# Graph layer: edge attention, edge perceptron and node update with normalisation

A Trainium2 kernel in raw Bass, and a series of changes to it. Each change is traced through the code, then its result is given.

The kernel runs as a chain of phases, each a `Block` in which every engine has its own program and explicit semaphores carry the ordering that an engine's own queue does not give. Edges are sorted into 128-slot tiles by source window, with NT = 832 tiles handled in groups of G = 4 and in pairs of groups that alternate between two buffer slots. Within a group, one-hot matmuls gather or sum rows per window, and the window numbers are loaded into registers that select table columns. Attention contributions are scattered to `c.row_dram` by `weigh` and summed into `c.vals` by `collect`. `nodes1` and `nodes2` walk the NW = 49 node windows through `each_window`, with two slots for loads and stores and single buffers such as `res`, `mv` and `rstd` for the normalisation.

## The inputs

The reference program's inputs, by name, type and shape:

~~~text
x: float32 [6250, 128]
src: int32 [100000]
dst: int32 [100000]
edge_attr_2: float32 [100000, 2]
edge_attr_8: float32 [100000, 8]
L0_gnn_Wq: float32 [128, 128]
L0_gnn_bq: float32 [128]
L0_gnn_Wk: float32 [128, 128]
L0_gnn_bk: float32 [128]
L0_gnn_Wv: float32 [128, 128]
L0_gnn_bv: float32 [128]
L0_gnn_Wo: float32 [128, 128]
L0_gnn_bo: float32 [128]
L1_gnn_eW1: float32 [258, 128]
L1_gnn_eb1: float32 [128]
L1_gnn_eW2: float32 [128, 128]
L1_gnn_eb2: float32 [128]
L1_gnn_nW1: float32 [256, 128]
L1_gnn_nb1: float32 [128]
L1_gnn_nW2: float32 [128, 128]
L1_gnn_nb2: float32 [128]
~~~

## The kernel

This version passes the check below. Parts that the changes do not touch are left out, as marked.

~~~python
from contextlib import ExitStack
import concourse.bass as bass
from concourse import mybir
ALU = mybir.AluOpType
ACT = mybir.ActivationFunctionType
AX_X = mybir.AxisListType.X
F32 = mybir.dt.float32
BF16 = mybir.dt.bfloat16
I32 = mybir.dt.int32
P = 128
N = 6250
E = 100000
F = 128
H = 8
D = F // H
NW = -(-N // P)
NP = NW * P
LAST = N - (NW - 1) * P
EL = 125
ET = E // EL
G = 4
NT = -(-(E // P + NW) // (2 * G)) * 2 * G
SLOTS = NT * P
PAIRS = NT // (2 * G)
R = 16
C_ATTR, C_DST, C_SL, C_DL, C_ROW = 8, 10, 11, 12, 13
CW = 132
NOROW = float(1 << 20)
BIG = float(2 ** 100)
EPS = 1e-5
PG = 8
PB = ET // PG
EC = 10
RF = NT // 16
CF = 8
class Ctx:
    pass
def semaphores(nc, stack, names):
    return [stack.enter_context(nc.semaphore(n)) for n in names.split()]
class Epoch(ExitStack):
    def enter_context(self, context):
        got = super().enter_context(context)
        self.taken = [*self.taken, got] if hasattr(self, "taken") else [got]
        return got
def wait_count(eng, sem, count):
    if not isinstance(count, int) or count > 0:
        eng.wait_ge(sem, count)
def constants(c):
    nc, k = c.nc, c.stack
    sb = lambda n, s, d: k.enter_context(nc.sbuf_tensor(n, s, d))
# ... lines 51 to 60 left out
    with ExitStack() as t:
        ii = t.enter_context(nc.sbuf_tensor("iota_int", [P, P], I32))
# ... lines 63 to 78 left out
def project(c, a):
# ... lines 80 to 83 left out
    with ExitStack() as t:
        w = t.enter_context(nc.sbuf_tensor("w_qkv", [P, 3 * F], F32))
        bias = t.enter_context(nc.sbuf_tensor("b_qkv", [P, 3 * F], F32))
        xt = t.enter_context(nc.sbuf_tensor("xt", [P, 2, P], F32))
        kt = t.enter_context(nc.sbuf_tensor("k_rows", [P, 2, F], F32))
        ps = [t.enter_context(nc.psum_tensor(f"ps_qkv{b}", [P, 512], F32)) for b in range(2)]
# ... lines 90 to 96 left out
                def load(win, n, cols):
                    sp.dma_start(xt[:, n, 0:cols], a["xT"][:, bass.ds(win * P, cols)]).then_inc(s_x[n], 16)
                def store(win, n, use):
                    sp.wait_ge(s_q[n], 3 * use)
                    sp.dma_start(c.k_dram[bass.ds(win * P, P), :], kt[:, n, :]).then_inc(s_k[n], 16)
# ... lines 102 to 151 left out
        def _(dve):
            n = 0
            if scale is not None:
                dve.tensor_scalar(c.work[:, :], c.work[:, :], scale, None, ALU.mult).then_inc(s_rest, 1)
                dve.wait_ge(s_rest, 1)
                n = 1
            for j in range(3):
                dve.tensor_copy(c.tab[:, j, :], c.work[:, :]).then_inc(s_part, 1)
                if j < 2:
                    dve.wait_ge(s_part, j + 1)
                    dve.tensor_tensor(c.work[:, :], c.work[:, :], c.tab[:, j, :], ALU.subtract).then_inc(s_rest, 1)
                    dve.wait_ge(s_rest, n + j + 1)
SIDES = ("src", "dst")
# ... lines 165 to 172 left out
        def _(pool):
            for s in SIDES:
                pool.memset(e.ids[s][:, :], NW * P).then_inc(s_def, 1)
            pool.memset(e.attr[:, :], 0.0).then_inc(s_def, 1)
            pool.memset(e.mask[:, :], 0.0).then_inc(s_def, 1)
            pool.memset(e.rec[:, :, C_ROW:R], 0.0).then_inc(s_def, 1)
            pool.memset(c.rfill[:, :, :], 0.0).then_inc(s_zero, 1)
            pool.memset(c.fill[:, :, :], 0.0).then_inc(s_zero, 1)
            pool.wait_ge(s_zero, 2)
            pool.memset(c.rfill[:, :, C_SL:C_SL + 1], -1.0).then_inc(s_def, 1)
            pool.memset(c.rfill[:, :, C_ROW:C_ROW + 1], NOROW).then_inc(s_def, 1)
            pool.memset(c.fill[:, :, F:F + 1], -1.0).then_inc(s_def, 1)
        @block.sync
        def _(sp):
            sp.wait_ge(s_def, 8)
            for s in SIDES:
                sp.dma_start(e.ids[s][0:EL, :], a[s].rearrange("(p t) -> p t", p=EL)).then_inc(s_in, 16)
            sp.dma_start(e.attr[0:EL, :], a["edge_attr_2"].rearrange("(p t) c -> p (t c)", p=EL)).then_inc(s_in, 16)
            sp.dma_start(e.mask[0:EL, :], a["edge_attr_8"].rearrange("(p t) c -> p (t c)", p=EL)).then_inc(s_in, 16)
            for j in range(NT // RF):
                sp.dma_start(c.rec_dram[:, j * RF * R:(j + 1) * RF * R],
                             c.rfill[:, :, :].rearrange("p t r -> p (t r)")).then_inc(s_fill, 16)
            for j in range(NT // CF):
                sp.dma_start(c.row_dram[:, j * CF * CW:(j + 1) * CF * CW],
                             c.fill[:, :, :].rearrange("p t r -> p (t r)")).then_inc(s_fill, 16)
        @block.vector
        def _(dve):
            dve.wait_ge(s_in, 64)
            for n, s in enumerate(SIDES):
                dve.tensor_scalar(e.tmpi[:, n, :], e.ids[s][:, :], 7, None, ALU.arith_shift_right).then_inc(s_win, 1)
                dve.wait_ge(s_win, 2 * n + 1)
                dve.tensor_copy(e.hi[s][:, :], e.tmpi[:, n, :]).then_inc(s_win, 1)
                dve.wait_ge(s_win, 2 * n + 2)
                dve.tensor_scalar(e.tmpi[:, n, :], e.ids[s][:, :], P - 1, None, ALU.bitwise_and).then_inc(s_lane, 1)
                dve.wait_ge(s_lane, 2 * n + 1)
                col = C_SL if s == "src" else C_DL
                dve.tensor_copy(e.rec[:, :, col], e.tmpi[:, n, :]).then_inc(s_lane, 1)
            dve.tensor_copy(e.rec[:, :, C_DST], e.ids["dst"][:, :]).then_inc(s_rcopy, 1)
        @block.scalar
        def _(act):
            act.wait_ge(s_in, 64)
            act.activation(e.rec[:, :, 0:H], e.mask[:, :].rearrange("p (t h) -> p t h", h=H), ACT.Copy).then_inc(s_rcopy, 1)
            act.activation(e.rec[:, :, C_ATTR:C_ATTR + 2], e.attr[:, :].rearrange("p (t h) -> p t h", h=2),
                           ACT.Copy).then_inc(s_rcopy, 1)
# ... lines 217 to 219 left out
def count_windows(c, e):
# ... lines 221 to 225 left out
    with ExitStack() as t:
        sb = lambda n, s, d: t.enter_context(nc.sbuf_tensor(n, s, d))
# ... lines 228 to 239 left out
        ps_c = [t.enter_context(nc.psum_tensor(f"ps_count{n}", [P, 512], F32)) for n in range(2)]
        ps_e = t.enter_context(nc.psum_tensor("ps_ends", [P, 512], F32))
        ps_w = [t.enter_context(nc.psum_tensor(f"ps_win{n}", [P, 512], F32)) for n in range(4)]
        IT = ET // EC
        HT = NT // 2
        with nc.Block() as block:
            @block.gpsimd
            def _(pool):
                pool.memset(zero[:, :], 0.0).then_inc(s_z, 1)
                pool.memset(one[:, :], 1.0).then_inc(s_z, 1)
                pool.memset(endc[:, :], 1e9).then_inc(s_z, 1)
                pool.iota(tii[:, :], pattern=[[1, NT]], base=0, channel_multiplier=0).then_inc(s_io, 1)
                pool.wait_ge(s_io, 1)
                pool.tensor_copy(tio[:, :], tii[:, :]).then_inc(s_io, 1)
# ... lines 254 to 315 left out
def place_edges(c, e):
# ... lines 317 to 323 left out
    IT = ET // PG
    with ExitStack() as t:
        sb = lambda n, s, d: t.enter_context(nc.sbuf_tensor(n, s, d))
# ... lines 327 to 338 left out
        ps = {s: t.enter_context(nc.psum_tensor("ps_before_" + s, [P, 512], F32)) for s in SIDES}
# ... lines 340 to 414 left out
                            out[:, half, j, :], None, bounds_check=SLOTS - 1, oob_is_err=False).then_inc(s_sent[half], 16)
                with pool.Fori(0, IT // 2) as i:
                    for half in range(2):
                        send(2 * i + half, half)
                for half in range(2):
                    pool.wait_ge(s_sent[half], 16 * PG * (IT // 2))
def source_windows(eng, c, side, t0):
    return [eng.value_load(c.win[side][0:1, bass.ds(t0 + k, 1)], min_val=0, max_val=NW - 1) for k in range(G)]
def lane_onehot(dve, c, lanes, out):
    return dve.tensor_tensor(out, c.iota[:, :].unsqueeze(1).to_broadcast([P, G, P]),
                             lanes.unsqueeze(2).to_broadcast([P, G, P]), ALU.is_equal)
def load_records(c):
    nc = c.nc
    (s_r,) = semaphores(nc, c.sems, "records_in")
    with nc.Block() as block:
        @block.sync
        def _(sp):
            sp.dma_start(c.rec[:, :, :].rearrange("p t r -> p (t r)"), c.rec_dram[:, :]).then_inc(s_r, 16)
            sp.wait_ge(s_r, 16)
        @block.vector
        def _(dve):
            dve.memset(c.mtab[:, :], -1e30)
def score(c):
# ... lines 438 to 442 left out
    s_k = semaphores(nc, c.stack, "sc_k_in0 sc_k_in1")
    s_turn, s_init, s_isel = semaphores(nc, c.sems, "sc_gather_turn sc_init sc_sel_zeroed")
    with ExitStack() as t:
        sb = lambda n, s, d: t.enter_context(nc.sbuf_tensor(n, s, d))
# ... lines 447 to 458 left out
        psq = [t.enter_context(nc.psum_tensor(f"ps_q{b}", [P, 512], F32)) for b in range(2)]
        pst = t.enter_context(nc.psum_tensor("ps_oht", [P, 1024], BF16))
        psp = t.enter_context(nc.psum_tensor("ps_pt", [P, 1024], BF16))
        psm = [t.enter_context(nc.psum_tensor(f"ps_spread{b}", [P, 1024], F32)) for b in range(2)]
        with nc.Block() as block:
# ... lines 464 to 487 left out
            def _(dve):
# ... lines 489 to 509 left out
                    dve.tensor_copy(c.sc[:, bass.ds(g * G * H, G * H)], flat)
                    dve.wait_ge(s_hi, g + 1)
                    dve.tensor_tensor(rest[:, :], flat, parts[:, b, 0:G * H], ALU.subtract).then_inc(s_rest, 1)
                    dve.wait_ge(s_rest, g + 1)
                    dve.tensor_copy(parts[:, b, G * H:2 * G * H], rest[:, :]).then_inc(s_parts, 1)
                def back(g):
                    win = source_windows(dve, c, "src", g * G)
                    for k in range(G):
                        dve.wait_ge(s_mx, G * g + k + 1)
                        dve.tensor_reduce(red[:, k, :], psm[k % 2][:, :].rearrange("p (h e) -> p h e", h=H),
                                          AX_X, ALU.max).then_inc(s_red, 1)
                    for k in range(G):
                        dve.wait_ge(s_red, G * g + k + 1)
                        wait_count(dve, s_max, G * g + k)
                        m = c.mtab[:, bass.ds(win[k] * H, H)]
                        dve.tensor_tensor(m, m, red[:, k, :], ALU.max).then_inc(s_max, 1)
                def pair(i, last):
                    for b in range(2):
                        middle(2 * i + b, b, i + 1)
                    if not last:
                        for b in range(2):
                            front(2 * i + 2 + b, b)
                    for b in range(2):
                        back(2 * i + b)
# ... lines 534 to 550 left out
                def pair(i):
                    for b in range(2):
                        one_hots(2 * i + b, b)
                    for b in range(2):
                        split(2 * i + b, b)
# ... lines 556 to 559 left out
            def _(pe):
                pe.wait_ge(s_init, 2)
                def queries(g, b):
                    pe.wait_ge(s_oh, g + 1)
                    wait_count(pe, s_ohm, g)
                    for k in range(G):
                        ins = pe.transpose(pst[:, k * P:(k + 1) * P], oh[:, b, k, :], c.identb[:, :])
                    ins.then_inc(s_tr, 1)
                    win = source_windows(pe, c, "src", g * G)
                    pe.wait_ge(s_oht, g + 1)
                    wait_count(pe, s_prod, g - 1)
                    for k in range(G):
                        for j in range(3):
                            ins = pe.matmul(psq[b][:, k * F:(k + 1) * F], oht[:, b, k, :],
                                            c.tab[:, j, bass.ds(win[k] * F, F)], start=(j == 0), stop=(j == 2))
# ... lines 575 to 592 left out
                def pair(i):
                    for b in range(2):
                        queries(2 * i + b, b)
                    for b in range(2):
                        spread(2 * i + b, b)
# ... lines 598 to 600 left out
def split_maximum(c, mt):
    nc = c.nc
    s_hi, s_rest = semaphores(nc, c.sems, "max_hi max_rest")
    with ExitStack() as t:
        rest = t.enter_context(nc.sbuf_tensor("max_rests", [P, NW * H], F32))
        with nc.Block() as block:
            @block.vector
            def _(dve):
                dve.tensor_copy(mt[:, 0, :], c.mtab[:, :]).then_inc(s_hi, 1)
                dve.wait_ge(s_hi, 1)
                dve.tensor_tensor(rest[:, :], c.mtab[:, :], mt[:, 0, :], ALU.subtract).then_inc(s_rest, 1)
                dve.wait_ge(s_rest, 1)
                dve.tensor_copy(mt[:, 1, :], rest[:, :])
def exps(c):
# ... lines 615 to 619 left out
    with ExitStack() as t:
        sb = lambda n, s, d: t.enter_context(nc.sbuf_tensor(n, s, d))
# ... lines 622 to 630 left out
        pst = t.enter_context(nc.psum_tensor("ps_ex_oht", [P, 1024], BF16))
        psm = [t.enter_context(nc.psum_tensor(f"ps_ex_m{b}", [P, 512], F32)) for b in range(2)]
        psd = t.enter_context(nc.psum_tensor("ps_sums", [P, 512], F32))
        with nc.Block() as block:
            @block.gpsimd
            def _(pool):
                pool.memset(zero[:, :], 0.0).then_inc(s_z, 1)
# ... lines 638 to 661 left out
                def pair(i, last):
                    for b in range(2):
                        middle(2 * i + b, b)
                    for b in range(2):
                        split(2 * i + b, b)
                    if not last:
                        for b in range(2):
                            front(2 * i + 2 + b, b)
# ... lines 670 to 687 left out
                def pair(i):
                    for b in range(2):
                        turned(2 * i + b, b)
                    for b in range(2):
                        exp(2 * i + b, b)
# ... lines 693 to 696 left out
            def _(pe):
                pe.wait_ge(s_z, 1)
                pe.matmul(psd[:, 0:NW * H], c.ones[:, :], zero[:, 0:NW * H], start=True, stop=False)
                def maxima(g, b, win):
                    pe.wait_ge(s_oh, g + 1)
                    wait_count(pe, s_oht, g)
# ... lines 703 to 711 left out
                    ins.then_inc(s_m, 1)
                def sums(g, b, win):
                    pe.wait_ge(s_parts, g + 1)
                    for k in range(G):
                        for j in range(3):
                            ins = pe.matmul(psd[:, bass.ds(win[k] * H, H)], oh[:, b, k, :],
                                            parts[:, b, j, k * H:(k + 1) * H], start=False, stop=False,
                                            skip_group_check=True)
                    ins.then_inc(s_sum, 1)
                def pair(i):
                    wins = [source_windows(pe, c, "src", (2 * i + b) * G) for b in range(2)]
                    for b in range(2):
                        maxima(2 * i + b, b, wins[b])
                    for b in range(2):
                        sums(2 * i + b, b, wins[b])
                pair(0)
                with pe.Fori(1, PAIRS) as i:
                    pair(i)
                pe.matmul(psd[:, 0:NW * H], c.ones[:, :], zero[:, 0:NW * H], start=False, stop=True).then_inc(s_end, 1)
def normalise_values(c):
    nc = c.nc
# ... lines 733 to 735 left out
        def _(dve):
            dve.reciprocal(c.mtab[:, :], c.dtab[:, :]).then_inc(s_rec, 1)
            dve.wait_ge(s_rec, 1)
            dve.tensor_tensor(c.work[:, :].rearrange("p (j d) -> p j d", d=D),
                              c.vals[:, :].rearrange("p (j d) -> p j d", d=D),
                              c.mtab[:, :].unsqueeze(2).to_broadcast([P, NW * H, D]), ALU.mult)
def weigh(c):
    nc = c.nc
    names = "we_onehot we_turned we_onehot_t we_v we_index we_contrib we_lane"
    (s_oh, s_tr, s_oht, s_v, s_idx, s_con, s_lane) = semaphores(nc, c.sems, names)
    s_sent = semaphores(nc, c.stack, "we_sent0 we_sent1")
    s_turn, s_pad = semaphores(nc, c.sems, "we_scatter_turn we_padded")
    with ExitStack() as t:
        sb = lambda n, s, d: t.enter_context(nc.sbuf_tensor(n, s, d))
        oh = sb("we_oh", [P, 2, G, P], BF16)
        oht = sb("we_oht", [P, 2, G, P], BF16)
        idx = sb("we_idx", [P, 2, G], I32)
        con = sb("we_rows", [P, 2, G, CW], F32)
        pst = t.enter_context(nc.psum_tensor("ps_we_oht", [P, 1024], BF16))
        psv = [t.enter_context(nc.psum_tensor(f"ps_v{b}", [P, 512], F32)) for b in range(2)]
        with nc.Block() as block:
            @block.gpsimd
            def _(pool):
# ... lines 759 to 761 left out
                    pool.wait_ge(s_idx, g + 1)
                    pool.sem_inc(s_turn, 1)
                    for k in range(G):
                        pool.indirect_dma_start(c.row_rows, bass.IndirectOffsetOnAxis(ap=idx[:, b, k:k + 1], axis=0),
                                                con[:, b, k, :], None, bounds_check=SLOTS - 1, oob_is_err=False
                                                ).then_inc(s_sent[b], 16)
                pool.wait_ge(s_pad, 1)
                with pool.Fori(0, PAIRS) as i:
                    for b in range(2):
                        scatter(2 * i + b, b)
                for b in range(2):
                    pool.wait_ge(s_sent[b], 16 * G * PAIRS)
            @block.vector
            def _(dve):
                dve.memset(con[:, :, :, F + 1:CW], 0.0).then_inc(s_pad, 1)
                def front(g, b):
                    wait_count(dve, s_tr, g - 1)
                    lane_onehot(dve, c, c.rec[:, bass.ds(g * G, G), C_SL], oh[:, b]).then_inc(s_oh, 1)
                def middle(g, b):
                    wait_count(dve, s_sent[b], 8 * G * (g - b))
                    rec = c.rec[:, bass.ds(g * G, G), :]
                    dve.tensor_copy(idx[:, b, :], rec[:, :, C_ROW]).then_inc(s_idx, 1)
                    dve.tensor_copy(con[:, b, :, F], rec[:, :, C_DL]).then_inc(s_lane, 1)
                    dve.wait_ge(s_v, g + 1)
                    ex = c.sc[:, bass.ds(g * G * H, G * H)].rearrange("p (k h) -> p k h", h=H)
# ... lines 787 to 789 left out
                def pair(i, last):
                    for b in range(2):
                        middle(2 * i + b, b)
                        if not last:
                            front(2 * i + 2 + b, b)
# ... lines 795 to 801 left out
            def _(act):
                def turned(g, b):
                    act.wait_ge(s_tr, g + 1)
                    wait_count(act, s_v, g - 1)
                    act.activation(oht[:, b].rearrange("p k n -> p (k n)"), pst[:, 0:G * P], ACT.Copy).then_inc(s_oht, 1)
                for b in range(2):
                    turned(b, b)
                with act.Fori(1, PAIRS) as i:
                    for b in range(2):
                        turned(2 * i + b, b)
            @block.tensor
            def _(pe):
                def values(g, b):
                    win = source_windows(pe, c, "src", g * G)
                    pe.wait_ge(s_oh, g + 1)
                    wait_count(pe, s_oht, g)
                    for k in range(G):
                        ins = pe.transpose(pst[:, k * P:(k + 1) * P], oh[:, b, k, :], c.identb[:, :])
                    ins.then_inc(s_tr, 1)
                    pe.wait_ge(s_oht, g + 1)
# ... lines 822 to 832 left out
CB = 4
def collect(c):
# ... lines 835 to 837 left out
    with ExitStack() as t:
        sb = lambda n, s, d: t.enter_context(nc.sbuf_tensor(n, s, d))
        cin = sb("co_rows", [P, CB, G, CW], F32)
        oh = sb("co_oh", [P, 2, G, P], F32)
        ps = [t.enter_context(nc.psum_tensor(f"ps_co{b}", [P, 512], F32)) for b in range(2)]
        IT = NT // (G * CB)
        with nc.Block() as block:
            @block.sync
            def _(sp):
                def load(g, r):
                    wait_count(sp, s_mm, g - CB + 1)
                    sp.dma_start(cin[:, r].rearrange("p k c -> p (k c)"),
                                 c.row_dram[:, bass.ds(g * G * CW, G * CW)]).then_inc(s_in[r], 16)
                for r in range(CB):
                    load(r, r)
                with sp.Fori(1, IT) as i:
                    for r in range(CB):
                        load(CB * i + r, r)
            @block.vector
            def _(dve):
                dve.memset(c.vals[:, :], 0.0).then_inc(s_add, 1)
                def front(g, r, use):
                    dve.wait_ge(s_in[r], 16 * use)
                    wait_count(dve, s_mm, g - 1)
                    lane_onehot(dve, c, cin[:, r, :, F], oh[:, r % 2]).then_inc(s_oh, 1)
                def back(g, r):
                    win = source_windows(dve, c, "dst", g * G)
                    dve.wait_ge(s_mm, g + 1)
                    for k in range(G):
                        dve.wait_ge(s_add, G * g + k + 1)
                        acc = c.vals[:, bass.ds(win[k] * P, P)]
                        dve.tensor_tensor(acc, acc, ps[r % 2][:, k * P:(k + 1) * P], ALU.add).then_inc(s_add, 1)
                def lot(i, last):
# ... lines 871 to 880 left out
            def _(pe):
                def sums(g, r):
                    pe.wait_ge(s_oh, g + 1)
                    wait_count(pe, s_add, G * (g - 1) + 1)
# ... lines 885 to 890 left out
                with pe.Fori(1, IT) as i:
                    for r in range(CB):
                        sums(CB * i + r, r)
def each_window(eng, body):
    for b in range(2):
        body(b, b, 1)
    with eng.Fori(1, NW // 2) as i:
        for b in range(2):
            body(2 * i + b, b, i + 1)
    body(NW - 1, 0, NW // 2 + 1)
def row_vector(v, n):
    return v.rearrange("(o n) -> o n", o=1).to_broadcast([P, n])
def nodes1(c, a):
    nc = c.nc
    names = ("n1_weights n1_acc n1_o n1_res n1_sum n1_stats n1_moments n1_std n1_rstd n1_shift n1_x1 n1_turn n1_x1t "
             "n1_ab n1_a n1_b n1_act_turn n1_x1tab n1_dve_turn n1_set")
    (s_w, s_acc, s_o, s_res, s_sum, s_st, s_mv, s_std, s_rstd, s_shift, s_x1, s_tr, s_x1t, s_ab, s_a, s_b, s_turn,
     s_x1tab, s_dturn, s_set) = semaphores(nc, c.sems, names)
    s_x = semaphores(nc, c.sems, "n1_x0 n1_x1in")
    s_bo = semaphores(nc, c.sems, "n1_b_out0 n1_b_out1")
    s_xo = semaphores(nc, c.sems, "n1_x1_out0 n1_x1_out1")
    with ExitStack() as t:
        sb = lambda n, s, d: t.enter_context(nc.sbuf_tensor(n, s, d))
        wo = sb("w_o", [P, F], F32)
# ... lines 915 to 926 left out
        x1t = sb("n1_x1ts", [P, 2, P], F32)
        bt = sb("n1_bts", [P, 2, F], F32)
        pso = [t.enter_context(nc.psum_tensor(f"ps_o{b}", [P, 512], F32)) for b in range(2)]
        psx = [t.enter_context(nc.psum_tensor(f"ps_x{b}", [P, 512], F32)) for b in range(2)]
        psab = [t.enter_context(nc.psum_tensor(f"ps_ab{b}", [P, 512], F32)) for b in range(2)]
        with nc.Block() as block:
            @block.gpsimd
            def _(pool):
                pool.memset(eps[:, :], EPS).then_inc(s_set, 1)
                pool.memset(xr[:, :, :], 0.0).then_inc(s_set, 1)
            @block.sync
            def _(sp):
                sp.dma_start(wo[:, :], a["WoT"]).then_inc(s_w, 16)
                sp.dma_start(bo[:, :], row_vector(a["bo"], F)).then_inc(s_w, 16)
                sp.dma_start(w1[:, 0:F], a["eW1"][0:F, :]).then_inc(s_w, 16)
                sp.dma_start(w1[:, F:2 * F], a["eW1"][F:2 * F, :]).then_inc(s_w, 16)
                sp.dma_start(b1[:, :], row_vector(a["eb1"], F)).then_inc(s_w, 16)
                def load(w, b, use):
                    wait_count(sp, s_res, w - 1)
                    rows = LAST if isinstance(w, int) and w == NW - 1 else P
                    sp.dma_start(xr[0:rows, b, :], a["x"][bass.ds(w * P, rows), :]).then_inc(s_x[b], 16)
                def store(w, b, use):
                    sp.wait_ge(s_x1, w + 1)
                    sp.dma_start(c.x1_dram[bass.ds(w * P, P), :], x1[:, b, :]).then_inc(s_xo[b], 16)
                    sp.wait_ge(s_b, w + 1)
                    sp.dma_start(c.b_dram[bass.ds(w * P, P), :], bt[:, b, :]).then_inc(s_bo[b], 16)
                sp.wait_ge(s_set, 2)
                load(0, 0, 1)
                load(1, 1, 1)
                with sp.Fori(0, NW // 2 - 1) as i:
                    for b in range(2):
                        store(2 * i + b, b, 0)
                        load(2 * i + 2 + b, b, 0)
# ... lines 960 to 962 left out
                store(NW - 1, 0, 0)
                for b in range(2):
                    sp.wait_ge(s_xo[b], 16 * (NW // 2 + 1 - b))
                    sp.wait_ge(s_bo[b], 16 * (NW // 2 + 1 - b))
            @block.scalar
            def _(act):
                act.wait_ge(s_set, 2)
                def window(w, b, use):
                    wait_count(act, s_o, w - 1)
                    act.sem_inc(s_turn, 1)
                    act.activation(accs[:, b, :], c.vals[:, bass.ds(w * P, P)], ACT.Copy).then_inc(s_acc, 1)
                    act.wait_ge(s_mv, w + 1)
                    wait_count(act, s_rstd, w)
                    act.activation(std[:, :], mv[:, 1:2], ACT.Sqrt, bias=eps[:, 0:1]).then_inc(s_std, 1)
                    act.wait_ge(s_tr, w + 1)
                    wait_count(act, s_ab, w - 1)
                    act.activation(x1t[:, b, :], psx[b][:, 0:P], ACT.Copy).then_inc(s_x1t, 1)
                    act.wait_ge(s_x1t, w + 1)
                    act.sem_inc(s_turn, 1)
                    act.activation(c.x1t[:, bass.ds(w * P, P)], x1t[:, b, :], ACT.Copy).then_inc(s_x1tab, 1)
                each_window(act, window)
            @block.tensor
            def _(pe):
                pe.wait_ge(s_w, 80)
                def window(w, b, use):
                    pe.wait_ge(s_acc, w + 1)
                    wait_count(pe, s_res, w - 1)
                    pe.matmul(pso[b][:, 0:F], accs[:, b, :], wo[:, :], start=True, stop=True).then_inc(s_o, 1)
                    pe.wait_ge(s_x1, w + 1)
                    wait_count(pe, s_x1t, w - 1)
                    pe.transpose(psx[b][:, 0:P], x1[:, b, :], c.ident[:, :]).then_inc(s_tr, 1)
                    pe.wait_ge(s_x1t, w + 1)
                    wait_count(pe, s_b, w - 1)
                    pe.matmul(psab[b][:, 0:2 * F], x1t[:, b, :], w1[:, :], start=True, stop=True).then_inc(s_ab, 1)
                each_window(pe, window)
            @block.vector
            def _(dve):
                dve.wait_ge(s_w, 80)
                def window(w, b, use):
                    dve.wait_ge(s_x[b], 16 * use)
                    dve.wait_ge(s_o, w + 1)
                    dve.tensor_tensor(res[:, :], pso[b][:, 0:F], xr[:, b, :], ALU.add).then_inc(s_res, 1)
                    dve.wait_ge(s_res, w + 1)
                    dve.tensor_tensor(res[:, :], res[:, :], bo[:, :], ALU.add).then_inc(s_sum, 1)
                    dve.wait_ge(s_sum, w + 1)
                    normalise(dve, c, w, res, stats, mv, std, rstd, (s_st, s_mv, s_std, s_rstd, s_dturn))
                    wait_count(dve, s_xo[b], 16 * (use - 1))
# ... lines 1010 to 1017 left out
def normalise(dve, c, w, res, stats, mv, std, rstd, sems):
    s_st, s_mv, s_std, s_rstd, s_turn = sems
    dve.bn_stats(stats[:, :], res[:, :]).then_inc(s_st, 1)
    dve.wait_ge(s_st, w + 1)
    dve.sem_inc(s_turn, 1)
    dve.bn_aggr(mv[:, :], stats[:, :]).then_inc(s_mv, 1)
    dve.wait_ge(s_std, w + 1)
    dve.reciprocal(rstd[:, :], std[:, :]).then_inc(s_rstd, 1)
    dve.wait_ge(s_rstd, w + 1)
def edges(c, a):
    nc = c.nc
# ... lines 1029 to 1032 left out
    s_b = semaphores(nc, c.stack, "ed_b_in0 ed_b_in1")
    (s_turn,) = semaphores(nc, c.sems, "ed_gather_turn")
    with ExitStack() as t:
        sb = lambda n, s, d: t.enter_context(nc.sbuf_tensor(n, s, d))
# ... lines 1037 to 1049 left out
        pst = t.enter_context(nc.psum_tensor("ps_ed_oht", [P, 1024], BF16))
        psa = t.enter_context(nc.psum_tensor("ps_ed_att", [P, 512], F32))
        psz = [t.enter_context(nc.psum_tensor(f"ps_z{b}", [P, 512], F32)) for b in range(2)]
        pso = [t.enter_context(nc.psum_tensor(f"ps_ed_o{b}", [P, 512], F32)) for b in range(2)]
        pss = [t.enter_context(nc.psum_tensor(f"ps_ed_s{b}", [P, 512], F32)) for b in range(2)]
        with nc.Block() as block:
            @block.sync
            def _(sp):
                sp.dma_start(w2[:, :], a["eW2"]).then_inc(s_w, 16)
                sp.dma_start(b2[:, :], row_vector(a["eb2"], F)).then_inc(s_w, 16)
                sp.wait_ge(s_selz, 1)
                for k in range(G):
                    sp.dma_start(wc[2 * k:2 * k + 2, k, :], a["eW1"][2 * F:2 * F + 2, :]).then_inc(s_w, 16)
# ... lines 1063 to 1080 left out
            def _(dve):
                dve.wait_ge(s_sel, 1)
                dve.wait_ge(s_w, 16 * (G + 2))
                dve.memset(c.vals[:, :], 0.0).then_inc(s_add, 1)
                def front(g, b):
# ... lines 1086 to 1091 left out
                def middle(g, b):
                    dve.wait_ge(s_o, g + 1)
                    wait_count(dve, s_f, g - 1)
                    dve.tensor_tensor(ob[:, b, :].rearrange("p (k f) -> p k f", k=G),
                                      pso[b][:, :].rearrange("p (k f) -> p k f", k=G),
                                      b2[:, :].unsqueeze(1).to_broadcast([P, G, F]), ALU.add).then_inc(s_ob, 1)
                    wait_count(dve, s_sum, g - 1)
                    dve.tensor_copy(ohf[:, b].rearrange("p k n -> p (k n)"),
                                    oh[:, b].rearrange("p k n -> p (k n)")).then_inc(s_ohf, 1)
                def back(g, b):
                    win = source_windows(dve, c, "src", g * G)
                    dve.wait_ge(s_sum, g + 1)
                    for k in range(G):
                        dve.wait_ge(s_add, G * g + k + 1)
                        acc = c.vals[:, bass.ds(win[k] * P, P)]
                        dve.tensor_tensor(acc, acc, pss[b][:, k * P:(k + 1) * P], ALU.add).then_inc(s_add, 1)
                def pair(i, last):
                    for b in range(2):
                        middle(2 * i + b, b)
                    if not last:
                        for b in range(2):
                            dve.wait_ge(s_ohf, 2 * i + b + 1)
                            front(2 * i + 2 + b, b)
                    for b in range(2):
                        back(2 * i + b, b)
# ... lines 1117 to 1123 left out
            def _(act):
# ... lines 1125 to 1130 left out
                def hidden(g, b):
                    act.wait_ge(s_z, g + 1)
                    wait_count(act, s_o, g - 1)
                    act.activation(h[:, b, :], psz[b][:, :], ACT.Silu).then_inc(s_h, 1)
                def feature(g, b):
                    act.wait_ge(s_ob, g + 1)
                    wait_count(act, s_sum, g - 1)
                    act.activation(ef[:, b].rearrange("p k f -> p (k f)"), ob[:, b, :], ACT.Silu).then_inc(s_f, 1)
                def pair(i):
                    for b in range(2):
                        turned(2 * i + b, b)
                    for b in range(2):
                        hidden(2 * i + b, b)
                    for b in range(2):
                        feature(2 * i + b, b)
                pair(0)
                with act.Fori(1, PAIRS) as i:
                    pair(i)
            @block.tensor
            def _(pe):
                pe.wait_ge(s_w, 16 * (G + 2))
                def inputs(g, b, use):
                    win = source_windows(pe, c, "src", g * G)
                    pe.wait_ge(s_oh, g + 1)
                    wait_count(pe, s_oht, g)
                    for k in range(G):
                        ins = pe.transpose(pst[:, k * P:(k + 1) * P], oh[:, b, k, :], c.identb[:, :])
                    ins.then_inc(s_tr, 1)
                    pe.wait_ge(s_at, g + 1)
# ... lines 1160 to 1173 left out
                def second(g, b):
                    pe.wait_ge(s_h, g + 1)
                    wait_count(pe, s_ob, g - 1)
                    for k in range(G):
                        ins = pe.matmul(pso[b][:, k * F:(k + 1) * F], h[:, b, k * P:(k + 1) * P], w2[:, :],
                                        start=True, stop=True)
                    ins.then_inc(s_o, 1)
                def sums(g, b):
                    pe.wait_ge(s_f, g + 1)
                    pe.wait_ge(s_ohf, g + 1)
                    wait_count(pe, s_add, G * (g - 1) + 1)
                    for k in range(G):
                        ins = pe.matmul(pss[b][:, k * P:(k + 1) * P], ef[:, b, k, :], ohf[:, b, k, :],
                                        start=True, stop=True)
                    ins.then_inc(s_sum, 1)
                def pair(i):
                    for b in range(2):
                        inputs(2 * i + b, b, i + 1)
                    for b in range(2):
                        second(2 * i + b, b)
                    for b in range(2):
                        sums(2 * i + b, b)
                pair(0)
                with pe.Fori(1, PAIRS) as i:
                    pair(i)
def nodes2(c, a, out):
    nc = c.nc
    names = "n2_weights n2_pre n2_hid n2_o n2_res n2_sum n2_stats n2_moments n2_std n2_rstd n2_y n2_turn n2_set"
    (s_w, s_pre, s_hid, s_o, s_res, s_sum, s_st, s_mv, s_std, s_rstd, s_y, s_dturn, s_set) = semaphores(nc, c.sems, names)
    s_x = semaphores(nc, c.sems, "n2_x0 n2_x1")
    s_out = semaphores(nc, c.sems, "n2_out0 n2_out1")
    with ExitStack() as t:
        sb = lambda n, s, d: t.enter_context(nc.sbuf_tensor(n, s, d))
        wx = sb("w_nx", [P, F], F32)
        wa = sb("w_na", [P, F], F32)
# ... lines 1209 to 1217 left out
        rstd = sb("n2_rstds", [P, 1], F32)
        eps = sb("n2_eps", [P, 1], F32)
        y = sb("n2_ys", [P, 2, F], F32)
        psh = [t.enter_context(nc.psum_tensor(f"ps_h{b}", [P, 512], F32)) for b in range(2)]
        pso = [t.enter_context(nc.psum_tensor(f"ps_n2o{b}", [P, 512], F32)) for b in range(2)]
        with nc.Block() as block:
            @block.gpsimd
            def _(pool):
                pool.memset(eps[:, :], EPS).then_inc(s_set, 1)
                pool.memset(xr[:, :, :], 0.0).then_inc(s_set, 1)
            @block.sync
            def _(sp):
                sp.dma_start(wx[:, :], a["nW1"][0:F, :]).then_inc(s_w, 16)
                sp.dma_start(wa[:, :], a["nW1"][F:2 * F, :]).then_inc(s_w, 16)
                sp.dma_start(w2[:, :], a["nW2"]).then_inc(s_w, 16)
                sp.dma_start(b1[:, :], a["nb1"].rearrange("(n o) -> n o", o=1)).then_inc(s_w, 16)
                sp.dma_start(b2[:, :], row_vector(a["nb2"], F)).then_inc(s_w, 16)
                def load(w, b):
                    wait_count(sp, s_res, w - 1)
                    sp.dma_start(xr[:, b, :], c.x1_dram[bass.ds(w * P, P), :]).then_inc(s_x[b], 16)
                def store(w, b, rows=P):
                    sp.wait_ge(s_y, w + 1)
                    sp.dma_start(out[bass.ds(w * P, rows), :], y[0:rows, b, :]).then_inc(s_out[b], 16)
                sp.wait_ge(s_set, 2)
                load(0, 0)
                load(1, 1)
                with sp.Fori(0, NW // 2 - 1) as i:
                    for b in range(2):
                        store(2 * i + b, b)
                        load(2 * i + 2 + b, b)
# ... lines 1248 to 1254 left out
            def _(pe):
                pe.wait_ge(s_w, 80)
                def window(w, b, use):
                    wait_count(pe, s_hid, w - 1)
                    cols = bass.ds(w * P, P)
                    pe.matmul(psh[b][:, 0:P], wx[:, :], c.x1t[:, cols], start=True, stop=False)
                    pe.matmul(psh[b][:, 0:P], wa[:, :], c.vals[:, cols], start=False, stop=True).then_inc(s_pre, 1)
                    pe.wait_ge(s_hid, w + 1)
                    wait_count(pe, s_res, w - 1)
                    pe.matmul(pso[b][:, 0:F], hid[:, b, :], w2[:, :], start=True, stop=True).then_inc(s_o, 1)
                each_window(pe, window)
            @block.scalar
            def _(act):
                act.wait_ge(s_w, 80)
                act.wait_ge(s_set, 2)
                def window(w, b, use):
                    act.wait_ge(s_pre, w + 1)
                    wait_count(act, s_o, w - 1)
                    act.activation(hid[:, b, :], psh[b][:, 0:P], ACT.Silu, bias=b1[:, 0:1]).then_inc(s_hid, 1)
                    act.wait_ge(s_mv, w + 1)
                    wait_count(act, s_rstd, w)
                    act.activation(std[:, :], mv[:, 1:2], ACT.Sqrt, bias=eps[:, 0:1]).then_inc(s_std, 1)
                each_window(act, window)
            @block.vector
            def _(dve):
                dve.wait_ge(s_w, 80)
                def window(w, b, use):
                    dve.wait_ge(s_x[b], 16 * use)
                    dve.wait_ge(s_o, w + 1)
                    wait_count(dve, s_y, w)
                    dve.tensor_tensor(res[:, :], pso[b][:, 0:F], xr[:, b, :], ALU.add).then_inc(s_res, 1)
                    dve.wait_ge(s_res, w + 1)
                    dve.tensor_tensor(res[:, :], res[:, :], b2[:, :], ALU.add).then_inc(s_sum, 1)
                    dve.wait_ge(s_sum, w + 1)
                    normalise(dve, c, w, res, stats, mv, std, rstd, (s_st, s_mv, s_std, s_rstd, s_dturn))
                    wait_count(dve, s_out[b], 16 * (use - 1))
                    dve.tensor_scalar(y[:, b, :], res[:, :], mv[:, 0:1], rstd[:, 0:1], ALU.subtract,
                                      ALU.mult).then_inc(s_y, 1)
                each_window(dve, window)
def clear_semaphores(c, sems):
# ... lines 1295 to 1297 left out
        def _(pool):
            for s in sems:
                pool.sem_clear(s)
def program(nc, a, out, upto="all", dbg=None):
    with ExitStack() as stack:
        c = Ctx()
        c.nc, c.stack = nc, stack
        dram = lambda n, s: nc.dram_tensor(n, s, F32, kind="Internal").ap()
        c.k_dram = dram("k_rows_dram", [NP, F])
        c.b_dram = dram("b_rows_dram", [NP, F])
        c.x1_dram = dram("x1_rows_dram", [NP, F])
        c.rec_dram = dram("records_dram", [P, NT * R])
        c.rec_rows = c.rec_dram.rearrange("p (t r) -> (p t) r", r=R)
        c.row_dram = dram("contributions_dram", [P, NT * CW])
        c.row_rows = c.row_dram.rearrange("p (t r) -> (p t) r", r=CW)
        sb = lambda st, n, s, d: st.enter_context(nc.sbuf_tensor(n, s, d))
        with Epoch() as c.sems:
            constants(c)
            c.work = sb(stack, "work", [P, NP], F32)
            c.vals = sb(stack, "vals", [P, NP], F32)
            c.tab = sb(stack, "tab", [P, 3, NP], BF16)
            project(c, a)
# ... lines 1320 to 1358 left out
def kernel(**inputs):
# ... lines 1360 to 1368 left out
    for name, v in given.items():
        v = np.ascontiguousarray(v)
        arrays[f"in_{name}_dram"] = v
        a[name] = nc.dram_tensor(f"in_{name}_dram", v.shape, mybir.dt.from_np(v.dtype), kind="ExternalInput").ap()
    out = nc.dram_tensor("out_dram", (N, F), F32, kind="ExternalOutput").ap()
# ... lines 1374 to 1377 left out
~~~

## The check

Each version is built for the chip and then run in the instruction-level simulator with its race detector on. The run must end, and the outputs must be finite and agree with the reference within bounds. A version can fail by a data race (a PSUM bank conflict among them), a semaphore race, a deadlock, NaN or inf, wrong values, a read of memory that it has not written, or a refusal by the build. The simulator fills memory that was never written with NaN and refuses most reads of bytes that still belong to an earlier tile.

## Change 1, to the kernel above

~~~diff
--- before.py
+++ after.py
@@ -1281,7 +1281,6 @@
                 def window(w, b, use):
                     dve.wait_ge(s_x[b], 16 * use)
                     dve.wait_ge(s_o, w + 1)
-                    wait_count(dve, s_y, w)
                     dve.tensor_tensor(res[:, :], pso[b][:, 0:F], xr[:, b, :], ALU.add).then_inc(s_res, 1)
                     dve.wait_ge(s_res, w + 1)
                     dve.tensor_tensor(res[:, :], res[:, :], b2[:, :], ALU.add).then_inc(s_sum, 1)
~~~

In `nodes2`, the vector engine's `window` no longer waits on `s_y` before the `tensor_tensor` that adds `pso[b]` and `xr` into `res`. Two things are to be checked: whether the previous window's `tensor_scalar` has finished reading `res` before that `tensor_tensor` overwrites it, and whether the remaining waits order that same `tensor_scalar`'s reads of `mv` and `rstd` before `normalise` rewrites them.

Window 0 ends with the `tensor_scalar` that reads `res[:, :]` and, on completion, raises `s_y` to 1. `res` has no slot index, so window 1's first `tensor_tensor` writes the same bytes. Two waits now stand before it. `s_x[1] >= 16` comes from `load(1, 1)`, issued ahead of every store. `s_o >= 2` comes from a matmul behind `pe.wait_ge(s_hid, w + 1)`, and the scalar engine reaches the `Silu` that raises `s_hid` to 2 after `s_mv >= 1`, which is window 0's `bn_aggr`.

The vector engine's own last wait, `s_rstd >= 1`, reaches back to `reciprocal`. The `tensor_scalar` comes after both. The Trainium skill, "VectorE: DVE Perf Modes", calls the drain between vector instructions a start gap and no data fence, so adjacency gives no order, and the write to `res` races with that read.

`mv` is rewritten by `bn_aggr` after waits for `s_res`, `s_sum` and `s_st` at 2. All are raised by instructions behind the `tensor_scalar` in a strict FIFO, and `reciprocal` rewrites `rstd` later still. Those reads are ordered; `res` alone is exposed.

Verdict: it fails with a data race.

Result: the version failed with a data race.

~~~text
RaceCondition: Single-core race (core 0)
WRITE(n2_ress) without proper synchronization with prior op READ(n2_ress) which is DVE instruction #11402, but this WRITE is only synchronized with DVE instructions through #11401.
Prior Instruction I-7481 : DVE TensorScalarPtr wait:S[n2_rstd]>=1 out=[dt.float32@n2_ys_set:[[256, 128], [1, 128]]] in=[dt.float32@n2_ress_set:[[128, 128], [1, 128]], dt.float32@n2_mvs_set:[[2, 128], [1, 1]], dt.float32@n2_rstds_set:[[1, 128], [1, 1]]] op0=AluOpType.subtract reverse0=False op1=AluOpType.mult reverse1=False apply_transpose=False is_tensor_scalar_addr=False is_scalar_tensor_tensor=False is_tensor_tensor_scan=False negate_second_output=False  update:S[n2_y]++1
[cut]
~~~

## Change 2, to the kernel above

~~~diff
--- before.py
+++ after.py
@@ -744,7 +744,7 @@
     names = "we_onehot we_turned we_onehot_t we_v we_index we_contrib we_lane"
     (s_oh, s_tr, s_oht, s_v, s_idx, s_con, s_lane) = semaphores(nc, c.sems, names)
     s_sent = semaphores(nc, c.stack, "we_sent0 we_sent1")
-    s_turn, s_pad = semaphores(nc, c.sems, "we_scatter_turn we_padded")
+    (s_turn,) = semaphores(nc, c.sems, "we_scatter_turn")
     with ExitStack() as t:
         sb = lambda n, s, d: t.enter_context(nc.sbuf_tensor(n, s, d))
         oh = sb("we_oh", [P, 2, G, P], BF16)
@@ -765,7 +765,6 @@
                         pool.indirect_dma_start(c.row_rows, bass.IndirectOffsetOnAxis(ap=idx[:, b, k:k + 1], axis=0),
                                                 con[:, b, k, :], None, bounds_check=SLOTS - 1, oob_is_err=False
                                                 ).then_inc(s_sent[b], 16)
-                pool.wait_ge(s_pad, 1)
                 with pool.Fori(0, PAIRS) as i:
                     for b in range(2):
                         scatter(2 * i + b, b)
@@ -773,7 +772,7 @@
                     pool.wait_ge(s_sent[b], 16 * G * PAIRS)
             @block.vector
             def _(dve):
-                dve.memset(con[:, :, :, F + 1:CW], 0.0).then_inc(s_pad, 1)
+                dve.memset(con[:, :, :, F:CW], 0.0)
                 def front(g, b):
                     wait_count(dve, s_tr, g - 1)
                     lane_onehot(dve, c, c.rec[:, bass.ds(g * G, G), C_SL], oh[:, b]).then_inc(s_oh, 1)
@@ -903,9 +902,9 @@
 def nodes1(c, a):
     nc = c.nc
     names = ("n1_weights n1_acc n1_o n1_res n1_sum n1_stats n1_moments n1_std n1_rstd n1_shift n1_x1 n1_turn n1_x1t "
-             "n1_ab n1_a n1_b n1_act_turn n1_x1tab n1_dve_turn n1_set")
+             "n1_ab n1_a n1_b n1_act_turn n1_x1tab n1_dve_turn")
     (s_w, s_acc, s_o, s_res, s_sum, s_st, s_mv, s_std, s_rstd, s_shift, s_x1, s_tr, s_x1t, s_ab, s_a, s_b, s_turn,
-     s_x1tab, s_dturn, s_set) = semaphores(nc, c.sems, names)
+     s_x1tab, s_dturn) = semaphores(nc, c.sems, names)
     s_x = semaphores(nc, c.sems, "n1_x0 n1_x1in")
     s_bo = semaphores(nc, c.sems, "n1_b_out0 n1_b_out1")
     s_xo = semaphores(nc, c.sems, "n1_x1_out0 n1_x1_out1")
@@ -930,10 +929,6 @@
         psx = [t.enter_context(nc.psum_tensor(f"ps_x{b}", [P, 512], F32)) for b in range(2)]
         psab = [t.enter_context(nc.psum_tensor(f"ps_ab{b}", [P, 512], F32)) for b in range(2)]
         with nc.Block() as block:
-            @block.gpsimd
-            def _(pool):
-                pool.memset(eps[:, :], EPS).then_inc(s_set, 1)
-                pool.memset(xr[:, :, :], 0.0).then_inc(s_set, 1)
             @block.sync
             def _(sp):
                 sp.dma_start(wo[:, :], a["WoT"]).then_inc(s_w, 16)
@@ -950,7 +945,6 @@
                     sp.dma_start(c.x1_dram[bass.ds(w * P, P), :], x1[:, b, :]).then_inc(s_xo[b], 16)
                     sp.wait_ge(s_b, w + 1)
                     sp.dma_start(c.b_dram[bass.ds(w * P, P), :], bt[:, b, :]).then_inc(s_bo[b], 16)
-                sp.wait_ge(s_set, 2)
                 load(0, 0, 1)
                 load(1, 1, 1)
                 with sp.Fori(0, NW // 2 - 1) as i:
@@ -966,7 +960,6 @@
                     sp.wait_ge(s_bo[b], 16 * (NW // 2 + 1 - b))
             @block.scalar
             def _(act):
-                act.wait_ge(s_set, 2)
                 def window(w, b, use):
                     wait_count(act, s_o, w - 1)
                     act.sem_inc(s_turn, 1)
@@ -997,6 +990,8 @@
                 each_window(pe, window)
             @block.vector
             def _(dve):
+                dve.memset(eps[:, :], EPS)
+                dve.memset(xr[:, :, :], 0.0)
                 dve.wait_ge(s_w, 80)
                 def window(w, b, use):
                     dve.wait_ge(s_x[b], 16 * use)
@@ -1198,8 +1193,8 @@
                     pair(i)
 def nodes2(c, a, out):
     nc = c.nc
-    names = "n2_weights n2_pre n2_hid n2_o n2_res n2_sum n2_stats n2_moments n2_std n2_rstd n2_y n2_turn n2_set"
-    (s_w, s_pre, s_hid, s_o, s_res, s_sum, s_st, s_mv, s_std, s_rstd, s_y, s_dturn, s_set) = semaphores(nc, c.sems, names)
+    names = "n2_weights n2_pre n2_hid n2_o n2_res n2_sum n2_stats n2_moments n2_std n2_rstd n2_y n2_turn"
+    (s_w, s_pre, s_hid, s_o, s_res, s_sum, s_st, s_mv, s_std, s_rstd, s_y, s_dturn) = semaphores(nc, c.sems, names)
     s_x = semaphores(nc, c.sems, "n2_x0 n2_x1")
     s_out = semaphores(nc, c.sems, "n2_out0 n2_out1")
     with ExitStack() as t:
@@ -1221,10 +1216,6 @@
         psh = [t.enter_context(nc.psum_tensor(f"ps_h{b}", [P, 512], F32)) for b in range(2)]
         pso = [t.enter_context(nc.psum_tensor(f"ps_n2o{b}", [P, 512], F32)) for b in range(2)]
         with nc.Block() as block:
-            @block.gpsimd
-            def _(pool):
-                pool.memset(eps[:, :], EPS).then_inc(s_set, 1)
-                pool.memset(xr[:, :, :], 0.0).then_inc(s_set, 1)
             @block.sync
             def _(sp):
                 sp.dma_start(wx[:, :], a["nW1"][0:F, :]).then_inc(s_w, 16)
@@ -1238,7 +1229,6 @@
                 def store(w, b, rows=P):
                     sp.wait_ge(s_y, w + 1)
                     sp.dma_start(out[bass.ds(w * P, rows), :], y[0:rows, b, :]).then_inc(s_out[b], 16)
-                sp.wait_ge(s_set, 2)
                 load(0, 0)
                 load(1, 1)
                 with sp.Fori(0, NW // 2 - 1) as i:
@@ -1266,7 +1256,6 @@
             @block.scalar
             def _(act):
                 act.wait_ge(s_w, 80)
-                act.wait_ge(s_set, 2)
                 def window(w, b, use):
                     act.wait_ge(s_pre, w + 1)
                     wait_count(act, s_o, w - 1)
@@ -1277,11 +1266,11 @@
                 each_window(act, window)
             @block.vector
             def _(dve):
+                dve.memset(eps[:, :], EPS)
                 dve.wait_ge(s_w, 80)
                 def window(w, b, use):
                     dve.wait_ge(s_x[b], 16 * use)
                     dve.wait_ge(s_o, w + 1)
-                    wait_count(dve, s_y, w)
                     dve.tensor_tensor(res[:, :], pso[b][:, 0:F], xr[:, b, :], ALU.add).then_inc(s_res, 1)
                     dve.wait_ge(s_res, w + 1)
                     dve.tensor_tensor(res[:, :], res[:, :], b2[:, :], ALU.add).then_inc(s_sum, 1)
~~~

The setup memsets of `weigh`, `nodes1` and `nodes2` run on the vector engine without semaphores, `con`'s now covering column `F`; `nodes2`'s `xr` memset and `s_y` wait go. Two things are to be checked: whether `con`'s memset is ordered before the `tensor_copy` into column `F` and the scatter, and whether `nodes1`'s memset of `xr` is ordered before the `load` DMAs into it.

`dve.memset(con[:, :, :, F:CW], 0.0)` writes columns 128 to 131 of both slots and increments nothing. `middle(0, 0)` then writes column 128 of slot 0 with `dve.tensor_copy(con[:, b, :, F], rec[:, :, C_DL])`. Ahead of that copy, `wait_count(dve, s_sent[b], 8 * G * (g - b))` has count 0, and the copy into `idx` has no wait. `front` waits on `s_tr` with counts -1 and 0 for groups 0 and 1. `dve.wait_ge(s_v, g + 1)` comes after the copy.

So two vector instructions write the same words with no completion wait between them, which is a race on `con`. The scatter is covered: `pool.wait_ge(s_idx, g + 1)` waits for a vector instruction queued behind the memset in a strict FIFO.

In `nodes1`, `load(0, 0, 1)` has wait count -1, and no semaphore ties it to the vector engine's memset of `xr`, a second race. `nodes2` also loses its order on `res`. Both come later: `weigh` fills `c.row_dram`, `collect` sums it into `c.vals`, and `nodes1` reads `c.vals`.

Verdict: it fails with a data race.

Result: the version failed with a data race.

~~~text
RaceCondition: Single-core race (core 0)
WRITE(we_rows) without proper synchronization with prior op WRITE(we_rows) which is DVE instruction #7253, but this WRITE is only synchronized with DVE instructions through #7252.
Prior Instruction I-3463 : DVE Memset out=[dt.float32@we_rows_set+128:[[1056, 128], [132, 8], [1, 4]]] mode=Const constant=0 
Current Instruction I-3467 : DVE TensorCopy out=[dt.float32@we_rows_set+128:[[1056, 128], [132, 4]]] in=[dt.float32@records_set+12:[[13312, 128], [16, 4]]]  update:S[we_lane]++1
~~~

## Change 3, to the kernel above

~~~diff
--- before.py
+++ after.py
@@ -1221,10 +1221,6 @@
         psh = [t.enter_context(nc.psum_tensor(f"ps_h{b}", [P, 512], F32)) for b in range(2)]
         pso = [t.enter_context(nc.psum_tensor(f"ps_n2o{b}", [P, 512], F32)) for b in range(2)]
         with nc.Block() as block:
-            @block.gpsimd
-            def _(pool):
-                pool.memset(eps[:, :], EPS).then_inc(s_set, 1)
-                pool.memset(xr[:, :, :], 0.0).then_inc(s_set, 1)
             @block.sync
             def _(sp):
                 sp.dma_start(wx[:, :], a["nW1"][0:F, :]).then_inc(s_w, 16)
@@ -1238,7 +1234,6 @@
                 def store(w, b, rows=P):
                     sp.wait_ge(s_y, w + 1)
                     sp.dma_start(out[bass.ds(w * P, rows), :], y[0:rows, b, :]).then_inc(s_out[b], 16)
-                sp.wait_ge(s_set, 2)
                 load(0, 0)
                 load(1, 1)
                 with sp.Fori(0, NW // 2 - 1) as i:
@@ -1266,7 +1261,6 @@
             @block.scalar
             def _(act):
                 act.wait_ge(s_w, 80)
-                act.wait_ge(s_set, 2)
                 def window(w, b, use):
                     act.wait_ge(s_pre, w + 1)
                     wait_count(act, s_o, w - 1)
@@ -1277,6 +1271,7 @@
                 each_window(act, window)
             @block.vector
             def _(dve):
+                dve.memset(eps[:, :], EPS)
                 dve.wait_ge(s_w, 80)
                 def window(w, b, use):
                     dve.wait_ge(s_x[b], 16 * use)
~~~

In `nodes2`, the GPSIMD block and the waits on `s_set` go, `eps` is set on the vector engine without a semaphore, and `xr` is no longer zeroed. Two things are to be checked: whether every row of `xr` that `window` reads is written by `load` from written rows of `c.x1_dram`, and whether the scalar engine's `Sqrt` reads `eps` only after its memset has completed.

Every `load` writes `xr[:, b, :]`, all 128 partitions and all F columns, from 128 rows of `c.x1_dram`. That tensor has NP = 49 * 128 = 6272 rows, so window 48 reads rows 6144 to 6271, inside it. `nodes1` stores `x1[:, b, :]` with P rows for every window, and its closing waits ask for 25 stores in slot 0 and 24 in slot 1, which makes 49. `window` reads a slot only after `s_x[b] >= 16 * use`, and `load(w, b)` waits for `s_res >= w - 1`, so one load per slot is in flight. Every byte read comes from a load; the zeros were always overwritten.

`dve.memset(eps[:, :], EPS)` is the first vector instruction. The `Sqrt` follows `act.wait_ge(s_mv, w + 1)`, and `s_mv` is raised by `bn_aggr`, behind two `tensor_tensor` and one `bn_stats`. The Trainium skill, "PSUM — Partial Sum Buffer", says the vector queue is strict FIFO and an attached increment fires on completion. The memset is therefore finished before `s_mv` reaches 1, and `eps` is never rewritten.

Verdict: it passes the check.

Result: the version passed the check.

## Change 4, to the kernel above

This one passes the check and is taken as given; a later change starts from it.

~~~diff
--- before.py
+++ after.py
@@ -1310,6 +1310,8 @@
         c.rec_rows = c.rec_dram.rearrange("p (t r) -> (p t) r", r=R)
         c.row_dram = dram("contributions_dram", [P, NT * CW])
         c.row_rows = c.row_dram.rearrange("p (t r) -> (p t) r", r=CW)
+        c.pe_regs = [nc.tensor.alloc_register(f"pe_window{k}") for k in range(2 * G)]
+        c.dve_regs = [nc.vector.alloc_register(f"dve_window{k}") for k in range(2 * G)]
         sb = lambda st, n, s, d: st.enter_context(nc.sbuf_tensor(n, s, d))
         with Epoch() as c.sems:
             constants(c)
~~~

## Change 5, on top of change 4

This one passes the check and is taken as given; later changes start from it.

~~~diff
--- before.py
+++ after.py
@@ -418,8 +418,9 @@
                         send(2 * i + half, half)
                 for half in range(2):
                     pool.wait_ge(s_sent[half], 16 * PG * (IT // 2))
-def source_windows(eng, c, side, t0):
-    return [eng.value_load(c.win[side][0:1, bass.ds(t0 + k, 1)], min_val=0, max_val=NW - 1) for k in range(G)]
+def load_windows(eng, c, regs, side, g, n=1):
+    eng.reg_load(regs[:n * G], c.win[side][0:1, bass.ds(g * G, n * G)])
+    return [eng.snap(r, min_val=0, max_val=NW - 1) for r in regs[:n * G]]
 def lane_onehot(dve, c, lanes, out):
     return dve.tensor_tensor(out, c.iota[:, :].unsqueeze(1).to_broadcast([P, G, P]),
                              lanes.unsqueeze(2).to_broadcast([P, G, P]), ALU.is_equal)
@@ -513,7 +514,7 @@
                     dve.wait_ge(s_rest, g + 1)
                     dve.tensor_copy(parts[:, b, G * H:2 * G * H], rest[:, :]).then_inc(s_parts, 1)
                 def back(g):
-                    win = source_windows(dve, c, "src", g * G)
+                    win = load_windows(dve, c, c.dve_regs, "src", g)
                     for k in range(G):
                         dve.wait_ge(s_mx, G * g + k + 1)
                         dve.tensor_reduce(red[:, k, :], psm[k % 2][:, :].rearrange("p (h e) -> p h e", h=H),
@@ -565,7 +566,7 @@
                     for k in range(G):
                         ins = pe.transpose(pst[:, k * P:(k + 1) * P], oh[:, b, k, :], c.identb[:, :])
                     ins.then_inc(s_tr, 1)
-                    win = source_windows(pe, c, "src", g * G)
+                    win = load_windows(pe, c, c.pe_regs, "src", g)
                     pe.wait_ge(s_oht, g + 1)
                     wait_count(pe, s_prod, g - 1)
                     for k in range(G):
@@ -719,11 +720,11 @@
                                             skip_group_check=True)
                     ins.then_inc(s_sum, 1)
                 def pair(i):
-                    wins = [source_windows(pe, c, "src", (2 * i + b) * G) for b in range(2)]
-                    for b in range(2):
-                        maxima(2 * i + b, b, wins[b])
-                    for b in range(2):
-                        sums(2 * i + b, b, wins[b])
+                    win = load_windows(pe, c, c.pe_regs, "src", 2 * i, 2)
+                    for b in range(2):
+                        maxima(2 * i + b, b, win[b * G:(b + 1) * G])
+                    for b in range(2):
+                        sums(2 * i + b, b, win[b * G:(b + 1) * G])
                 pair(0)
                 with pe.Fori(1, PAIRS) as i:
                     pair(i)
@@ -812,7 +813,7 @@
             @block.tensor
             def _(pe):
                 def values(g, b):
-                    win = source_windows(pe, c, "src", g * G)
+                    win = load_windows(pe, c, c.pe_regs, "src", g)
                     pe.wait_ge(s_oh, g + 1)
                     wait_count(pe, s_oht, g)
                     for k in range(G):
@@ -861,7 +862,7 @@
                     wait_count(dve, s_mm, g - 1)
                     lane_onehot(dve, c, cin[:, r, :, F], oh[:, r % 2]).then_inc(s_oh, 1)
                 def back(g, r):
-                    win = source_windows(dve, c, "dst", g * G)
+                    win = load_windows(dve, c, c.dve_regs, "dst", g)
                     dve.wait_ge(s_mm, g + 1)
                     for k in range(G):
                         dve.wait_ge(s_add, G * g + k + 1)
@@ -1099,7 +1100,7 @@
                     dve.tensor_copy(ohf[:, b].rearrange("p k n -> p (k n)"),
                                     oh[:, b].rearrange("p k n -> p (k n)")).then_inc(s_ohf, 1)
                 def back(g, b):
-                    win = source_windows(dve, c, "src", g * G)
+                    win = load_windows(dve, c, c.dve_regs, "src", g)
                     dve.wait_ge(s_sum, g + 1)
                     for k in range(G):
                         dve.wait_ge(s_add, G * g + k + 1)
@@ -1150,7 +1151,7 @@
             def _(pe):
                 pe.wait_ge(s_w, 16 * (G + 2))
                 def inputs(g, b, use):
-                    win = source_windows(pe, c, "src", g * G)
+                    win = load_windows(pe, c, c.pe_regs, "src", g)
                     pe.wait_ge(s_oh, g + 1)
                     wait_count(pe, s_oht, g)
                     for k in range(G):
~~~

## Change 6, on top of change 5

~~~diff
--- before.py
+++ after.py
@@ -1222,10 +1222,6 @@
         psh = [t.enter_context(nc.psum_tensor(f"ps_h{b}", [P, 512], F32)) for b in range(2)]
         pso = [t.enter_context(nc.psum_tensor(f"ps_n2o{b}", [P, 512], F32)) for b in range(2)]
         with nc.Block() as block:
-            @block.gpsimd
-            def _(pool):
-                pool.memset(eps[:, :], EPS).then_inc(s_set, 1)
-                pool.memset(xr[:, :, :], 0.0).then_inc(s_set, 1)
             @block.sync
             def _(sp):
                 sp.dma_start(wx[:, :], a["nW1"][0:F, :]).then_inc(s_w, 16)
@@ -1239,7 +1235,6 @@
                 def store(w, b, rows=P):
                     sp.wait_ge(s_y, w + 1)
                     sp.dma_start(out[bass.ds(w * P, rows), :], y[0:rows, b, :]).then_inc(s_out[b], 16)
-                sp.wait_ge(s_set, 2)
                 load(0, 0)
                 load(1, 1)
                 with sp.Fori(0, NW // 2 - 1) as i:
@@ -1267,7 +1262,6 @@
             @block.scalar
             def _(act):
                 act.wait_ge(s_w, 80)
-                act.wait_ge(s_set, 2)
                 def window(w, b, use):
                     act.wait_ge(s_pre, w + 1)
                     wait_count(act, s_o, w - 1)
@@ -1278,6 +1272,7 @@
                 each_window(act, window)
             @block.vector
             def _(dve):
+                dve.memset(eps[:, :], EPS)
                 dve.wait_ge(s_w, 80)
                 def window(w, b, use):
                     dve.wait_ge(s_x[b], 16 * use)
~~~

In `nodes2`, the GPSIMD memsets of `eps` and `xr` and both waits on `s_set` are removed, and the vector engine sets `eps` before its wait on `s_w`. Two things are to be checked: whether the `s_mv` wait orders the scalar engine's read of `eps` after the unsignalled memset, and whether the `load` DMAs fill all of `xr[:, b, :]` for every window, the last included.

`eps` is written once, by the first instruction of the vector program, over `eps[:, :]`. Its only reader printed is the scalar engine's `Sqrt`, which passes `bias=eps[:, 0:1]` behind `act.wait_ge(s_mv, w + 1)`. For w = 0 that needs one increment of `s_mv`, which `bn_aggr` gives inside `normalise`. Before `bn_aggr` can run, the vector engine has waited for `s_res`, `s_sum` and `s_st` at 1, each raised by a completed instruction behind the memset in a strict FIFO queue. The chain memset, `tensor_tensor`, `tensor_tensor`, `bn_stats`, `bn_aggr` closes before the first read, and the 48 later reads follow it.

`load` has no short form: it always copies `bass.ds(w * P, P)`, 128 rows, into all of `xr[:, b, :]`. For w = 48 these are rows 6144 to 6271 of a 6272-row tensor, and `nodes1` stores its last window with `store(NW - 1, 0, 0)`, P rows too. `window` reads slot 0 for the last time after `s_x[0] >= 400`, which takes 25 complete loads. No row of `xr` depends on an earlier zero.

Verdict: it passes the check.

Result: the version passed the check.
